# A change to a kernel

A Trainium2 kernel in raw Bass. Each change is traced through the code before it is run; then its result is given, and at the end why.

## The inputs

From the reference program:

~~~python
kernel_name = 'mk_adaln_ffn_d1_seqx_r8_f12fe8'
~~~

The reference program's inputs, by name, type and shape:

~~~text
x: float32 [4, 256, 128]
fside_16xSxS_0: float32 [16, 256, 256]
cond_64: float32 [4, 64]
mask_BxS_bk0: bool [4, 256]
L0_cond_g_in: float32 [128]
L0_cond_null_attn_bias: float32 [16]
L0_cond_Wq: float32 [128, 1024]
L0_cond_Wkv: float32 [128, 128]
L0_cond_Wo: float32 [1024, 128]
L0_cond_g_out: float32 [128]
L0_ffn_w_q: float32 [1024, 128]
L0_ffn_w_k: float32 [256, 128]
L0_ffn_w_v: float32 [256, 128]
L0_ffn_w_o: float32 [128, 1024]
L0_ffn_g1: float32 [128]
L0_ffn_g2: float32 [128]
L0_ffn_w_gate: float32 [8, 128]
L0_ffn_w1: float32 [8, 448, 128]
L0_ffn_w3: float32 [8, 448, 128]
L0_ffn_w2: float32 [8, 128, 448]
~~~

## The kernel

This version passes the check below. Parts that the changes do not touch are left out, as marked.

~~~python
from contextlib import ExitStack
import numpy as np
import concourse.bass as bass
from concourse import mybir
F32 = mybir.dt.float32
F32R = mybir.dt.float32r
BF16 = mybir.dt.bfloat16
U8 = mybir.dt.uint8
ALU = mybir.AluOpType
ACT = mybir.ActivationFunctionType
AX = mybir.AxisListType
P = 128
# ... lines 13 to 16 left out
def build(nc, x, bias, cond, mask, g_in, null_bias, Wq, Wkv, Wo, g_out, w_q, w_k, w_v, w_o,
          g1, g2, w_gate, w1, w3, w2, rope_tok, rope_feat, out, dbg=None):
    B, N, D = x.shape
    T = B * N // P
    NT = B * N
    DH = cond.shape[1]
    HA = bias.shape[0]
    PAIRS_A = HA // 2
    HB = w_q.shape[0] // D
    KVH = w_k.shape[0] // D
# ... lines 27 to 32 left out
    WG0 = T * E
    assert (B, N, D, DH) == (4, 256, P, 64) and FG == 7 and 2 * TAIL == P
    ctx = ExitStack()
    with ctx:
# ... lines 37 to 44 left out
        gout_b = sb("gout_b", [P, D])
        nk_b = sb("nk_b", [P, DH])
        vn_b = sb("vn_b", [P, DH])
        vn_c = sb("vn_c", [P, 1])
        nb_b = sb("nb_b", [P, HA])
        mask_u = sb("mask_u", [P, B, N], U8)
        x_sb = sb("x_sb", [P, T, D])
        xh = sb("xh", [P, T, D])
        xnT = sb("xnT", [P, NT])
        stats = sb("stats", [P, T, 6])
        mv = sb("mv", [P, T, 2])
        rstd = sb("rstd", [P, T])
        minus_half = sb("minus_half", [P, T])
        wkv_sb = sb("wkv_sb", [P, 2 * DH])
# ... lines 59 to 63 left out
        v_sb = sb("v_sb", [P, T, DH])
        wq_full = sb("wq_full", [P, HA * DH])
        u_sb = sb("u_sb", [P, HA])
        snull = sb("snull", [P, T, HA])
# ... lines 68 to 78 left out
        y_sb = sb("y_sb", [P, T, D])
        ssq = sb("ssq", [P, T])
# ... lines 81 to 94 left out
        kv_sb = sb("kv_sb", [P, T, 2 * KVH, D])
        k_rot = sb("k_rot", [P, T, KVH, D])
# ... lines 97 to 106 left out
        lg = sb("lg", [P, T, E])
        lgm = sb("lgm", [P, T])
        gates = px[0][:].rearrange("p k c -> p (k c)")
        above = gates[:, 0:512].rearrange("p (t e f) -> p t e f", t=T, e=E)
        equal = gates[:, 512:1024].rearrange("p (t e f) -> p t e f", t=T, e=E)
        below = sb("below", [P, E, E])
        rank = sb("rank", [P, T, E])
        rw = sb("rw", [P, T, E])
        rsm = sb("rsm", [P, T])
        hx = wq_full[:].rearrange("p (t d) -> p t d", t=T)
# ... lines 117 to 134 left out
        def ev(name):
            if name not in sems:
                sems[name] = sem(name)
            return sems[name]
        s_x, s_small, s_wkv, s_wqf, s_wo, s_mask = (sem(n) for n in
# ... lines 140 to 182 left out
            b = (0, 4, 4, 6)[order(kv, half)]
            return ps[:, b:b + 2, :].rearrange("p b (t g c) -> p (b t) g c", t=2, g=2)
        def key_bank(o):
            return 7 if o else 0
        def q_bank(f, k):
            return ((6, 7), (6, 2), (2, 4), (5, 4))[f][k] if f < 4 else 7
        W_KINDS = ((0, HB), (HB, 2 * KVH), (HB + 2 * KVH, HB))
        W_SLOTS = (tuple(range(3, 13)) + (14,), (13, 15) + tuple(range(16, 23)) + (24, 26),
                   (23, 25) + tuple(range(27, 35)) + (36,))
        W_ORDER = sorted((slot, kind, step) for kind in range(3) for step, slot in enumerate(W_SLOTS[kind]))
        W_PLACE = {(kind, step): n for n, (_, kind, step) in enumerate(W_ORDER)}
        def positive(n):
            return not isinstance(n, int) or n > 0
        def load13(eng, n):
            for j, w in enumerate((w1, w3)):
                both = w[bass.ts(n, 2)]
                whole = both[:, 0:FULL * P, :].rearrange("e (c p) d -> p e c d", p=P)
                for e in range(2):
                    eng.dma_start(w13[n][:, j * FG + 4 * e:j * FG + 4 * e + FULL, :], whole[:, e]).then_inc(ev(f"w13_in_{n}"), 16)
                    eng.dma_start(w13[n][e * TAIL:(e + 1) * TAIL, j * FG + FULL, :], both[e, FULL * P:FFN, :]).then_inc(ev(f"w13_in_{n}"), 16)
        def load2(eng, n):
            src = w2[bass.ts(n, 2)].rearrange("e (r a) f -> (e r) (a f)", a=2)
            eng.dma_start(w2_at[n % 2], src).then_inc(ev(f"w2_in_{n}"), 16)
        LOADS_13 = 8 * 16
        @block.sync
# ... lines 208 to 214 stand in the diff
                sp.dma_start(mask_u[DH * h:DH * h + 1], mask.partition_broadcast(1)).then_inc(s_mask, 16)
            for n, (dst, src) in enumerate([
                    (wraw[:, 0:HB, :], w_q.rearrange("(h p) d -> p h d", p=P)),
                    (wraw[:, HB:HB + KVH, :], w_k.rearrange("(h p) d -> p h d", p=P)),
                    (wraw[:, HB + KVH:HB + 2 * KVH, :], w_v.rearrange("(h p) d -> p h d", p=P)),
                    (wraw[:, HB + 2 * KVH:GB, :], w_o.rearrange("p (h d) -> p h d", d=D)),
                    (g1_c[:], g1.rearrange("(d o) -> d o", o=1)),
                    (g2_c[:], g2.rearrange("(d o) -> d o", o=1)),
                    (cs_tok[:], rope_tok.rearrange("(i p) a d -> p i a d", p=P)),
                    (cs_feat[:], rope_feat),
# ... lines 225 to 230 stand in the diff
            sp.dma_start(sq_swap[half:P, :], q_stat[0:half, 2, 0:HB]).then_inc(ev("scales_swapped"), 16)
            sp.wait_ge(ev("wo_turned"), 1)
            load13(sp, 0)
            sp.wait_ge(ev("k_turned"), KVH * 2)
            load2(sp, 0)
            sp.wait_ge(ev("ints13"), 1)
            load13(sp, 1)
            sp.wait_ge(ev("mixed_b"), UNITS_B)
            load2(sp, 1)
            load13(sp, 2)
            sp.wait_ge(ev("w2_turned"), 2)
            load2(sp, 2)
            sp.wait_ge(ev("ints13"), 2)
            load13(sp, 3)
            sp.wait_ge(ev("w2_turned"), 4)
            load2(sp, 3)
            tiles_of_out = out.rearrange("b (i p) d -> p (b i) d", p=P)
            for h in range(2):
                half = slice(h * (T // 2), (h + 1) * (T // 2))
                sp.wait_ge(ev("added_1"), E - 1 + h)
                sp.dma_start(tiles_of_out[:, half, :], hx[:, half, :]).then_inc(s_out, 16)
            sp.wait_ge(s_out, 32)
        @block.gpsimd
        def _(pool):
            pool.memset(masked[:], 0.0).then_inc(ev("mask_zeroed"), 1)
# ... lines 256 to 272 left out
            def inverse_root(dst, mean, n):
                pool.tensor_scalar(dst, mean, EPS, None, ALU.add).then_inc(ev("eps_added"), 1)
                roots[0] += 1
                pool.wait_ge(ev("eps_added"), roots[0])
                return pool.tensor_tensor(dst, dst, minus_half[:, 0:n], ALU.pow)
            def root_of_variance(half):
                hs = slice(half * 4, half * 4 + 4)
                pool.wait_ge(ev("ln2_stats"), half + 1)
                inverse_root(rstd[:, hs], mv[:, hs, 1], 4).then_inc(ev("ln2_root"), 1)
            def root_of_squares(name, half):
                hs = slice(half * 4, half * 4 + 4)
                pool.wait_ge(ev(name + "_sum"), half + 1)
                inverse_root(rstd[:, hs], ssq[:, hs], 4).then_inc(ev(name + "_root"), 1)
            for half in range(2):
                hs = slice(half * 4, half * 4 + 4)
                pool.wait_ge(s_dve0, 8 * half + 8)
                inverse_root(rstd[:, hs], mv[:, hs, 1], 4).then_inc(ev("rstd_ready"), 1)
            def mask_bias(hp, i):
# ... lines 291 to 294 left out
                pool.tensor_tensor(b, b, causal[:].unsqueeze(1).to_broadcast([P, 2, P]), ALU.add).then_inc(ev(f"bias{i}_masked"), 1)
# ... lines 296 to 314 left out
            def rope_sum(p, hd):
# ... lines 316 to 319 left out
                pool.tensor_tensor(qrT[p % 3][:, hd, :], qa[f % 2][:], qb[f % 2][:], ALU.add).then_inc(ev("q_summed"), 1)
# ... lines 321 to 333 left out
            def key_products(kv, half):
                pool.wait_ge(ev("k_dequantised"), order(kv, half) + 1)
                h = D // 2
                ts = slice(half * 4, half * 4 + 4)
# ... lines 338 to 348 left out
            def key_sum(kv, half):
                ts = slice(half * 4, half * 4 + 4)
# ... lines 351 to 353 left out
                pool.tensor_tensor(kr, kr, r, ALU.add).then_inc(ev("k_ready"), 1)
            def split(name, half, done):
                pool.wait_ge(ev(name), half * 2 + 2)
                cols = slice(half * HALF, (half + 1) * HALF)
                pool.tensor_tensor(x_lo[:, cols], xnT[:, cols], x_hi[:, cols].bitcast(F32), ALU.subtract).then_inc(ev(done), 1)
            root_of_variance(0)
            root_of_squares("rms1", 0)
            root_of_variance(1)
            split("xn1_ready", 0, "x_split")
            root_of_squares("rms1", 1)
            pool.wait_ge(ev("rms1_scaled"), 8)
            rope_sum(0, 0)
            pool.wait_ge(ev("kv_ints"), 1)
            rope_sum(0, 1)
            key_products(0, 0)
            key_sum(0, 0)
            rope_sum(1, 0)
            rope_sum(1, 1)
            for n in range(UNITS_B):
                if n:
                    normalise_b(n - 1)
                if n // 2 + 2 < 2 * PAIRS_B:
                    rope_sum(n // 2 + 2, n % 2)
                if n == 0:
                    split("xn1_ready", 1, "x_split")
                if n in (2, 6, 10):
                    keys = {2: (1, 0), 6: (0, 1), 10: (1, 1)}[n]
                    key_products(*keys)
                    key_sum(*keys)
                if n == 11:
                    scale13(0)
# ... lines 385 to 393 stand in the diff
            for n in range(2, E // 2):
                scale2(n)
# ... lines 396 to 412 stand in the diff
            for half in range(2):
                act.wait_ge(s_pe0, 4 * half + 4)
                act.activation(xnT[:, half * HALF:(half + 1) * HALF], ps[:, half, :], ACT.Copy,
                               scale=gin_c[:, 0:1]).then_inc(s_act0, 1)
            def exps(hp, u):
                i, bh, W = unit(u)
                act.wait_ge(s_max, hp * 4 + u + 1)
                for k in range(4):
                    ins = act.activation(px[u][:, k, 0:W + 1], px[u][:, k, 0:W + 1], ACT.Exp, bias=negm[u][:, k:k + 1], scale=-1.0,
                                         accum_out=sums[u][:, k:k + 1])
                ins.then_inc(s_exp, 1)
            def turned_copy(hp, u):
                act.wait_ge(s_turn, hp * 4 + u + 1)
                if not (hp * 4 + u < 2):
                    act.wait_ge(s_pv, hp * 4 + u - 1)
                act.activation(pt[u % 2][:, 0:4, :], ps[:, 4, :].rearrange("p (k c) -> p k c", k=4), ACT.Copy).then_inc(s_pta, 1)
            def mix_copy(hp, u):
                i, bh, W = unit(u)
                if not bh and not alone(hp, u):
                    return
                act.wait_ge(s_pv, hp * 4 + u + 1)
                n = 1 if alone(hp, u) else 2
                first = 2 * bh if alone(hp, u) else 0
                dst = oT[:, hp, :].rearrange("p (b i c) -> p b i c", b=B, i=2)[:, first:first + 2 * n, i, :]
                act.activation(dst, ps[:, 6, first * P:(first + 2 * n) * P].rearrange("p (b c) -> p b c", c=P), ACT.Identity,
                               bias=vn_c[:, 0:1]).then_inc(s_oev, 1)
# ... lines 439 to 443 left out
            def load_bias(hp, i):
                src = bias[bass.ts(hp, 2), i * P:(i + 1) * P, 0:(i + 1) * P].rearrange("h q k -> q h k")
                act.dma_start(bias_sb[i][:], src).then_inc(s_bias1 if i else s_bias0, 16)
# ... lines 447 to 456 left out
                act.wait_ge(ev("w_chain"), len(W_ORDER))
                g = HB + (hp - 5) * 4 + u
                act.activation(wraw[:, g, :], wraw[:, g, :], ACT.Copy, scale=q_stat[:, 2, g:g + 1]).then_inc(ev("w_dequantised"), 1)
            def pair(hp, last=False):
                for u in range(4):
                    after(mix_copy, hp, u, 4)
                    after(turned_copy_a, hp, u, 3)
                    if u == 3 and not last:
                        q_copy(hp + 1, 0)
                    after(exps, hp, u, 1)
                    scale_weights(hp * 4 + u)
                    if 5 <= hp < 5 + (GB - HB) // 4:
                        dequantise_b(hp, u)
                    if u == 0 and hp:
                        load_bias(hp, 0)
                    if last:
                        continue
                    if u == 2:
                        load_bias(hp + 1, 1)
                    if u == 3:
                        q_copy(hp + 1, 1)
            def turned_copy_a(hp, u):
                if u < 2:
                    turned_copy(hp, u)
            q_copy(0, 0)
            act.wait_ge(s_pe0, 10)
            act.activation(keys, ps[:, 2:4, :].rearrange("p b c -> p (b c)"), ACT.Copy, scale=float(DH) ** -0.5).then_inc(s_act0, 1)
            q_copy(0, 1)
            pair(0)
            for hp in range(1, PAIRS_A - 1):
                pair(hp)
            pair(PAIRS_A - 1, last=True)
            exps(PAIRS_A - 1, 3)
            mix_copy(PAIRS_A - 1, 0)
            for u in range(1, 4):
                turned_copy_a(PAIRS_A - 1, u)
                mix_copy(PAIRS_A - 1, u)
            halves = [slice(4 * h, 4 * h + 4) for h in range(2)]
            def square_sums(name, half):
                act.wait_ge(ev(name + "_y"), half + 1)
                for t in range(4 * half, 4 * half + 4):
                    ins = act.activation(squares[:, t * D:(t + 1) * D], y_sb[:, t, :], ACT.Square, scale=float(D) ** -0.5,
                                         accum_out=ssq[:, t:t + 1])
                ins.then_inc(ev(name + "_sum"), 1)
            def transposed_copy(half, bank, gain, done):
                cols = slice(half * HALF, (half + 1) * HALF)
                for dst in (xnT, x_hi):
                    act.activation(dst[:, cols], ps[:, bank, :], ACT.Copy, scale=gain[:, 0:1]).then_inc(ev(done), 1)
            act.wait_ge(ev("wq_turned"), 1)
            turned = ps[:, 4, :].bitcast(BF16).rearrange("p (h c) -> p h c", h=HB)
            act.activation(wqT[:], turned, ACT.Copy).then_inc(ev("wqT_ready"), 1)
            half = P // 2
            act.activation(wqrT[:, :, 0:half], turned[:, :, half:P], ACT.Copy).then_inc(ev("wqT_ready"), 1)
            act.activation(wqrT[:, :, half:P], turned[:, :, 0:half], ACT.Copy).then_inc(ev("wqT_ready"), 1)
            act.wait_ge(ev("wkv_turned"), 1)
            act.activation(wkvT[:], ps[:, 5, :], ACT.Copy).then_inc(ev("wkvT_ready"), 1)
# ... lines 513 to 518 left out
            def scale_kv(kv, half):
                act.wait_ge(ev("kv_inverse"), order(kv, half) + 1)
                for t in range(4):
                    for g in range(2):
                        dst = kv_sb[:, half * 4 + t, g * KVH + kv, :]
                        src = kv_psum(kv, half)[:, t, g, :] if order(kv, half) == 0 else dst
                        ins = act.activation(dst, src, ACT.Copy, scale=kv_stat[:, 3, kv, half, t * 2 + g:t * 2 + g + 1])
                ins.then_inc(ev("kv_scaled"), 1)
            def dequantise_kv(kv, half):
                act.wait_ge(ev("kv_ints"), order(kv, half) + 1)
                for g in range(2):
                    for t in range(4):
                        dst = kv_sb[:, half * 4 + t, g * KVH + kv, :]
                        ins = act.activation(dst, dst, ACT.Copy, scale=kv_stat[:, 2, kv, half, t * 2 + g:t * 2 + g + 1])
                    ins.then_inc(ev(("k_dequantised", "v_dequantised")[g]), 1)
# ... lines 534 to 544 left out
            scale_kv(0, 0)
            copy_kv(0, 1)
            dequantise_kv(0, 0)
            copy_kv(1, 1)
            copy_keys(0, 0)
            scale_kv(1, 0)
            def exps_b(n):
                i, half, hp, W, u = unit_b(n)
                act.wait_ge(ev("max_b"), n + 1)
                if n >= 4:
                    act.wait_ge(ev("turned_b"), n - 3)
                for k in range(4):
                    src = ps[:, k // 2, (k % 2) * W:(k % 2 + 1) * W] if i else ps[:, 2, k * W:(k + 1) * W]
                    ins = act.activation(px[u][:, k, 0:W], src, ACT.Exp, bias=negm[u][:, k:k + 1],
                                         accum_out=sums[u][:, k:k + 1])
                ins.then_inc(ev("exp_b"), 1)
            def turned_copy_b(n):
                if 4 in banks_b(n):
                    act.wait_ge(ev("turned_b"), n + 1)
                    if n >= 2:
                        act.wait_ge(ev("mixed_b"), n - 1)
                    act.activation(pt[n % 2][:, 0:4, :], ps[:, 4, :].rearrange("p (k c) -> p k c", k=4), ACT.Copy).then_inc(ev("copied_act_b"), 1)
            def mix_copy_b(n):
                i, half, hp, W, u = unit_b(n)
                act.wait_ge(ev("mixed_b"), n + 1)
                for hd in range(2):
                    dst = oT[:, 2 * hp + hd, :].rearrange("p (b i c) -> p b i c", b=B, i=2)[:, 2 * half:2 * half + 2, i, :]
                    ins = act.activation(dst, ps[:, 6, hd * 2 * P:(hd + 1) * 2 * P].rearrange("p (b c) -> p b c", b=2), ACT.Copy)
                ins.then_inc(ev("mix_copied_b"), 1)
            for n in range(UNITS_B):
                if n >= 3:
# ... lines 576 to 587 stand in the diff
            exps_b(last)
            mix_copy_b(last - 3)
            turned_copy_b(last - 2)
            square_sums("rms2", 0)
            mix_copy_b(last - 2)
            turned_copy_b(last - 1)
            mix_copy_b(last - 1)
            act.wait_ge(ev("wg_turned"), 1)
            act.activation(wgT[:], ps[:, 7, WG0:WG0 + E], ACT.Copy).then_inc(ev("wgT_ready"), 1)
            act.wait_ge(ev("rms2_turned"), 1)
            transposed_copy(0, 0, g2_c, "hn_ready")
            mix_copy_b(last)
            def copy13(n, part):
                act.wait_ge(ev("w13_turned"), 2 * n + part + 1)
                act.activation(w13T[n % 2][part], ps[:, 4 + part, :].bitcast(BF16)[:, 0:FG * P].rearrange("p (g c) -> p g c", c=P),
                               ACT.Copy).then_inc(ev("w13T_ready"), 1)
            def dequantise2(n, groups):
                if groups[0] == 0:
                    act.wait_ge(ev("ints2"), n + 1)
                for g in groups:
                    ins = act.activation(w2r[n][:, g, :], w2r[n][:, g, :], ACT.Copy, scale=st[n % 2][:, 2, 2 * FG + g:2 * FG + g + 1])
                if groups[-1] == FG - 1:
                    ins.then_inc(ev("w2_dequantised"), 1)
            def copy2(n, part):
                act.wait_ge(ev("w2_turned"), 2 * n + part + 1)
                natural = w2T[n % 2].rearrange("p c (r a) -> p c a r", a=2)
                if part == 0:
                    src = ps[:, 4, :].rearrange("p (c a e r) -> p e c a r", c=2, a=2, e=2)
                    for e in range(2):
                        ins = act.activation(natural[:, 4 * e:4 * e + 2], src[:, e], ACT.Copy)
                else:
                    src = ps[:, 5, 0:2 * P].rearrange("p (a e r) -> p e a r", a=2, e=2)
                    act.activation(natural[:, 2:FG:4], src, ACT.Copy)
# ... lines 621 to 665 left out
        def _(dve):
# ... lines 667 to 670 left out
            for half in range(2):
                if half:
                    dve.wait_ge(ev("second_half_of_x"), 16)
                else:
                    dve.wait_ge(s_x, 16)
                for t in range(half * 4, half * 4 + 4):
                    m0(dve.bn_stats(stats[:, t, :], x_sb[:, t, :]))
                for t in range(half * 4, half * 4 + 4):
                    dve.wait_ge(s_dve0, half * 4 + t + 1)
                    m0(dve.bn_aggr(mv[:, t, :], stats[:, t, :]))
            dve.wait_ge(s_wkv, 16)
            m0(dve.tensor_copy(wkk[:, 0:DH], wkv_sb[:, 0:DH]))
            m0(dve.tensor_copy(wkk[:, DH:P], wkv_sb[:, 0:DH]))
            for half in range(2):
                dve.wait_ge(ev("rstd_ready"), half + 1)
                for t in range(half * 4, half * 4 + 4):
                    m0(dve.tensor_scalar(xh[:, t, :], x_sb[:, t, :], mv[:, t, 0:1], rstd[:, t:t + 1], ALU.subtract, ALU.mult))
            dve.wait_ge(ev("null_key_in"), 16)
            dve.wait_ge(s_wqf, 16)
            prod = oT[:, 0, :]
            m0(dve.tensor_tensor(prod.rearrange("p (h c) -> p h c", h=HA), wq_full[:].rearrange("p (h c) -> p h c", h=HA),
                                 nk_b[:].unsqueeze(1).to_broadcast([P, HA, DH]), ALU.mult))
            dve.wait_ge(s_dve0, 27)
            m0(dve.tensor_reduce(u_sb[:], prod.rearrange("p (h c) -> p h c", h=HA), AX.X, ALU.add))
            dve.wait_ge(s_mask, 32)
            dve.wait_ge(ev("mask_zeroed"), 2)
            for h in range(2):
# ... lines 698 to 704 stand in the diff
            dve.wait_ge(s_dve0, 31)
            def values():
                dve.wait_ge(s_pe0, 13)
                m0(dve.tensor_tensor(v_sb[:], ps[:, 4:6, :].rearrange("p b (t c) -> p (b t) c", c=P)[:, :, DH:P],
                                     vn_b[:].unsqueeze(1).to_broadcast([P, T, DH]), ALU.subtract))
            def null_scores(hp, i, bh):
                return snull[:].rearrange("p (b i) h -> p b i h", i=2)[:, 2 * bh:2 * bh + 2, i, bass.ts(hp, 2)]
            def add(hp, u):
                i, bh, W = unit(u)
                if hp:
                    dve.wait_ge(s_turn, hp * 4 + u - 3)
                dve.tensor_reduce(px[u][:, :, W].rearrange("p (h b) -> p b h", b=2), null_scores(hp, i, bh).unsqueeze(3), AX.X, ALU.max)
                dve.wait_ge(s_scored, hp * 4 + u + 1)
                dve.wait_ge(ev(f"bias{i}_masked"), hp + 1)
                k = u % 2
                for hd in range(2):
                    for b2 in range(2):
                        n = 2 * hd + b2
                        ins = dve.tensor_tensor_reduce(px[u][:, n, 0:W], ps[:, 2 * k + hd, b2 * W:(b2 + 1) * W], bias_sb[i][:, hd, :],
                                                       -1.0, -MASKED, ALU.add, ALU.min, lowest[u][:, n:n + 1])
                ins.then_inc(s_added, 1)
            def rowmax(hp, u):
                i, bh, W = unit(u)
                dve.wait_ge(s_added, hp * 4 + u + 1)
                dve.tensor_tensor(negm[u][:].rearrange("p (h b) -> p b h", b=2), lowest[u][:].rearrange("p (h b) -> p b h", b=2),
                                  null_scores(hp, i, bh), ALU.min).then_inc(s_max, 1)
# ... lines 731 to 740 left out
            def pair(hp, last=False):
                for u in range(4):
                    after(turned_copy, hp, u, 3)
                    weight_step(hp * 8 + 2 * u)
                    add(hp, u)
# ... lines 746 to 750 left out
            def levels(st, done, count, step):
# ... lines 752 to 756 left out
                step(dve.tensor_scalar(st(4), st(4), MAGIC, MAGIC, ALU.add, ALU.min))
                step(dve.tensor_scalar(st(4), st(4), MAGIC - QMAX, None, ALU.max))
                return dve.tensor_scalar(st(5), st(4), -MAGIC, QMAX, ALU.add, ALU.add)
            def weight_step(slot):
# ... lines 761 to 766 left out
                at = slice(first_group, first_group + n)
                dst = wraw[:, at, :] if kind else wint[:]
# ... lines 769 to 789 left out
                elif i == 6:
                    ins = dve.tensor_scalar(first, first, MAGIC, MAGIC, ALU.add, ALU.min)
                elif i == 7:
                    ins = dve.tensor_scalar(first, first, MAGIC - QMAX, None, ALU.max)
                elif i == 8:
                    ins = dve.tensor_scalar(last, first, -MAGIC, QMAX, ALU.add, ALU.add)
                elif i == 9:
                    dve.wait_ge(ev("w_scaled"), sum(k[1] for k in W_KINDS[:kind + 1]) // 4)
                    ins = dve.scalar_tensor_tensor(out=w, in0=w, scalar=MAGIC, in1=wide(first), op0=ALU.add, op1=ALU.max)
                else:
                    ins = dve.scalar_tensor_tensor(out=dst, in0=w, scalar=-MAGIC, in1=wide(last), op0=ALU.add, op1=ALU.min)
# ... lines 801 to 813 left out
            def normalise_rms(name, half):
                dve.wait_ge(ev(name + "_root"), half + 1)
                hs = slice(half * 4, half * 4 + 4)
                for t in range(half * 4, half * 4 + 4):
                    dve.tensor_scalar(xh[:, t, :], y_sb[:, t, :], rstd[:, t:t + 1], None, ALU.mult).then_inc(ev(name + "_scaled"), 1)
# ... lines 819 to 824 left out
                    return a.rearrange("p (t g) -> p t g", g=2).unsqueeze(3).to_broadcast([P, 4, 2, D]) if wide else a
                return st
            def kv_max(kv, half, step):
                o = order(kv, half)
                if o:
                    dve.wait_ge(ev("kv_copied"), o)
                else:
                    dve.wait_ge(ev("kv_product"), 1)
                src = kvf(kv, half) if o else kv_psum(kv, half)
                dve.tensor_reduce(kv_st(kv, half)(0).rearrange("p (t g) -> p t g", g=2), src, AX.X, ALU.max)
            def kv_min(kv, half, step):
                src = kvf(kv, half) if order(kv, half) else kv_psum(kv, half)
                step(dve.tensor_reduce(kv_st(kv, half)(1).rearrange("p (t g) -> p t g", g=2), src, AX.X, ALU.min))
                levels(kv_st(kv, half), ev("kv_inverse"), order(kv, half) + 1, step)
            def output_psum(t):
                return ps[:, 7, t * P:(t + 1) * P] if t < T // 2 else ps[:, t // 2, (t % 2) * P:(t % 2 + 1) * P]
            def normalise_output(half):
                hs = slice(half * 4, half * 4 + 4)
                for t in range(half * 4, half * 4 + 4):
                    dve.wait_ge(s_wod, max(4, t // 2 * 2 + 2))
                    src = output_psum(t)
                    link(dve.bn_stats(stats[:, t, :], src))
                    ins = dve.bn_aggr(mv[:, t, :], stats[:, t, :])
                ins.then_inc(ev("ln2_stats"), 1)
                dve.wait_ge(ev("ln2_root"), half + 1)
                for t in range(half * 4, half * 4 + 4):
                    src = output_psum(t)
                    ins = dve.tensor_scalar(xh[:, t, :], src, mv[:, t, 0:1], rstd[:, t:t + 1], ALU.subtract, ALU.mult)
                link(ins)
                dve.tensor_tensor(y_sb[:, hs, :], xh[:, hs, :], gout_b[:].unsqueeze(1).to_broadcast([P, 4, D]),
                                  ALU.mult).then_inc(ev("rms1_y"), 1)
            def kv_low(kv, half, step):
                dve.wait_ge(ev("kv_scaled"), order(kv, half) + 1)
                w = kvf(kv, half)
                step(dve.scalar_tensor_tensor(out=w, in0=w, scalar=MAGIC, in1=kv_st(kv, half, True)(4), op0=ALU.add, op1=ALU.max))
            def kv_ints(kv, half, step):
                w = kvf(kv, half)
                dve.scalar_tensor_tensor(out=w, in0=w, scalar=-MAGIC, in1=kv_st(kv, half, True)(5),
                                         op0=ALU.add, op1=ALU.min).then_inc(ev("kv_ints"), 1)
            def rope_q(p, hd, k):
                f = p * 2 + hd
                h = 2 * (p % PAIRS_B) + hd
                dst, scale = ((qa, q_stat[:, 2, h:h + 1]), (qb, sq_swap[:, h:h + 1]))[k]
                dve.wait_ge(ev("q_product_b"), 2 * f + k + 1)
                if f >= 2:
                    dve.wait_ge(ev("q_summed"), f - 1)
                if f == 0 and k:
                    dve.wait_ge(ev("scales_swapped"), 32)
                bank = q_bank(f, k)
                dve.scalar_tensor_tensor(out=dst[f % 2][:].rearrange("p (b c) -> p b c", b=2),
                                         in0=ps[:, bank, :].rearrange("p (b c) -> p b c", b=2), scalar=scale,
                                         in1=cs_feat[:, k, :].unsqueeze(1).to_broadcast([P, 2, N]),
                                         op0=ALU.mult, op1=ALU.mult).then_inc(ev("q_rotated"), 1)
            def rowmax_b(n):
                i, half, hp, W, u = unit_b(n)
                dve.wait_ge(ev("scored_b"), n + 1)
                if i:
                    src = ps[:, 0:2, :].rearrange("p h (b c) -> p h b c", b=2)
                else:
                    src = ps[:, 2, :].rearrange("p (h b c) -> p h b c", h=2, b=2)
                dve.tensor_reduce(negm[u][:].rearrange("p (h b) -> p h b", h=2), src,
# ... lines 886 to 906 left out
            def max2(n):
                dve.wait_ge(ev(f"w2_in_{n}"), 16)
                dve.tensor_reduce(st[n % 2][:, 0, 2 * FG:3 * FG], w2r[n], AX.X, ALU.max)
            def min2(n):
                link(dve.tensor_reduce(st[n % 2][:, 1, 2 * FG:3 * FG], w2r[n], AX.X, ALU.min))
            def levels_c(n, groups):
# ... lines 913 to 922 left out
                link(dve.tensor_scalar(row(4), row(4), MAGIC, MAGIC, ALU.add, ALU.min))
                link(dve.tensor_scalar(row(4), row(4), MAGIC - QMAX, None, ALU.max))
                dve.tensor_scalar(row(5), row(4), -MAGIC, QMAX, ALU.add, ALU.add).then_inc(ev("levels"), 1)
            def low13(n):
                dve.wait_ge(ev("scaled13"), n + 1)
                link(dve.scalar_tensor_tensor(out=w13[n], in0=w13[n], scalar=MAGIC, in1=wide13(n, 4), op0=ALU.add, op1=ALU.max))
            def ints13(n):
# ... lines 930 to 932 left out
                dve.scalar_tensor_tensor(out=i13[:], in0=w13[n], scalar=-MAGIC, in1=wide13(n, 5),
                                         op0=ALU.add, op1=ALU.min).then_inc(ev("ints13"), 1)
            def low2(n):
                dve.wait_ge(ev("scaled2"), n + 1)
                link(dve.scalar_tensor_tensor(out=w2r[n], in0=w2r[n], scalar=MAGIC, in1=wide2(n, 4), op0=ALU.add, op1=ALU.max))
            def ints2(n):
                dve.wait_ge(ev("levels"), n + 2)
                dve.scalar_tensor_tensor(out=w2r[n], in0=w2r[n], scalar=-MAGIC, in1=wide2(n, 5),
                                         op0=ALU.add, op1=ALU.min).then_inc(ev("ints2"), 1)
            normalise_output(0)
            normalise_rms("rms1", 0)
            normalise_output(1)
            kv_max(0, 0, link)
            rope_q(0, 0, 0)
            rope_q(0, 0, 1)
            normalise_rms("rms1", 1)
            kv_min(0, 0, link)
            rope_q(0, 1, 0)
            rope_q(0, 1, 1)
            kv_low(0, 0, link)
            kv_ints(0, 0, link)
            for hd in range(2):
                for k in range(2):
                    rope_q(1, hd, k)
            kv_max(1, 0, link)
            kv_min(1, 0, link)
            def add_o(half, bank):
# ... lines 960 to 967 stand in the diff
                more = n // 2 + 2 < 2 * PAIRS_B
                if more:
                    rope_q(n // 2 + 2, n % 2, 0)
                rowmax_b(n)
                if more:
                    rope_q(n // 2 + 2, n % 2, 1)
                if n:
                    invert_b(n - 1)
                for work, a, b in between.get(n, []):
                    work(a, b, link)
                if n == 10:
                    max13(0)
                if n == 11:
# ... lines 981 to 991 stand in the diff
            last = UNITS_B - 1
            invert_b(last)
            add_o(0, 3)
            turned_copy_b(last - 2)
            turned_copy_b(last - 1)
            normalise_rms("rms2", 0)
            turned_copy_b(last)
            low2(0)
            ints2(0)
            def route(half, part):
                hs = slice(half * 4, half * 4 + 4)
                l, g, r = lg[:, hs, :], rw[:, hs, :], rank[:, hs, :]
                over, tied = above[:, hs], equal[:, hs]
                if part == 0:
                    dve.wait_ge(ev("logits"), half + 1)
                    dve.tensor_copy(l, ps[:, 7 - 3 * half, 0:4 * E].rearrange("p (t e) -> p t e", e=E)).then_inc(ev("logits_copied"), 1)
                    dve.wait_ge(ev("logits_copied"), half + 1)
                    link(dve.tensor_reduce(lgm[:, hs], l, AX.X, ALU.max, negate=True))
                    dve.tensor_tensor(l, l, lgm[:, hs].unsqueeze(2).to_broadcast([P, 4, E]), ALU.add).then_inc(ev("logits_shifted"), 1)
                if part == 1:
                    dve.wait_ge(ev("gates_exp"), half + 1)
                    dve.wait_ge(ev("b_const"), 2)
                    mine = l.unsqueeze(3).to_broadcast([P, 4, E, E])
                    other = l.unsqueeze(2).to_broadcast([P, 4, E, E])
                    dve.tensor_tensor(over, other, mine, ALU.is_gt)
                    link(dve.tensor_tensor(tied, other, mine, ALU.is_equal))
                    link(dve.tensor_tensor(tied, tied, below[:].unsqueeze(1).to_broadcast([P, 4, E, E]), ALU.mult))
                    link(dve.tensor_tensor(over, over, tied, ALU.add))
                    link(dve.tensor_reduce(r, over, AX.X, ALU.add))
                if part == 2:
                    link(dve.scalar_tensor_tensor(out=g, in0=r, scalar=2.0, in1=l, op0=ALU.is_lt, op1=ALU.mult))
                    link(dve.tensor_reduce(rsm[:, hs], g, AX.X, ALU.add))
                    link(dve.reciprocal(rsm[:, hs], rsm[:, hs]))
                    link(dve.tensor_tensor(g, g, rsm[:, hs].unsqueeze(2).to_broadcast([P, 4, E]), ALU.mult))
            route(0, 0)
            max13(1)
            route(0, 1)
            route(0, 2)
            min13(1)
            add_o(1, 6)
            def scale_up(n):
                s = n % FG
                dve.wait_ge(ev("up_product"), n + 1)
                dve.wait_ge(ev("gate_ready"), n + 1)
                if n >= NBUF:
                    dve.wait_ge(ev("down"), n - NBUF + 1)
                dve.scalar_tensor_tensor(out=up[n % NBUF], in0=ps[:, 2 * (n % 2) + 1, :],
                                         scalar=st[n // (2 * FG) % 2][:, 2, FG + s:FG + s + 1], in1=gate[n % NBUF],
                                         op0=ALU.mult, op1=ALU.mult).then_inc(ev("up_ready"), 1)
# ... lines 1041 to 1047 stand in the diff
                    dve.wait_ge(ev("added_1"), first - 1)
                dve.wait_ge(ev("down"), first * FG + (FG if e else FULL + 1))
                for t in range(4):
                    tile = half * 4 + t
                    ins = dve.scalar_tensor_tensor(out=hx[:, tile, :], in0=ps[:, 6 + e, t * P:(t + 1) * P],
                                                   scalar=rw[:, tile, 2 * q + e:2 * q + e + 1], in1=hx[:, tile, :],
                                                   op0=ALU.mult, op1=ALU.add)
                ins.then_inc(ev(f"added_{e}"), 1)
            for q in range(E // 2):
                late = 3 if q == 0 else 2
                for i in range(2 * FG):
                    scale_up(q * 2 * FG + i)
                    if q == 0 and i == 0:
                        max2(1)
                    if q == 0 and i == 1:
                        min2(1)
                        normalise_rms("rms2", 1)
                    if q == 0 and i in (5, 7):
                        route(1, i // 2 - 2)
                    if q == 0 and i == 8:
                        route(1, 2)
                    if q and i == 0:
                        add_expert(q - 1, 1, 0)
                    if q and i == 2:
                        add_expert(q - 1, 1, 1)
                    if i == 6:
# ... lines 1074 to 1076 left out
                    if q + 1 < E // 2:
                        if i == (1 if q == 0 else 0):
                            levels_c(q + 1, slice(0, 3 * FG))
# ... lines 1080 to 1087 left out
                    if q + 2 < E // 2:
# ... lines 1089 to 1092 left out
                        if i == (13 if q == 0 else 11):
                            max2(q + 2)
# ... lines 1095 to 1099 left out
        def _(pe):
            pe.wait_ge(s_ident, 2)
            for t in range(T):
# ... lines 1103 to 1110 left out
            def scores(hp, u):
# ... lines 1112 to 1116 left out
                for hd in range(2):
                    r = slice(hd * DH, (hd + 1) * DH)
# ... lines 1119 to 1121 left out
                for b2 in range(2):
                    for hd in range(2):
                        r = slice(hd * DH, (hd + 1) * DH)
# ... lines 1125 to 1146 left out
            def mix(hp, u):
# ... lines 1148 to 1155 left out
                for b2 in range(2):
                    for jt in range(i + 1):
                        for hd in range(2):
                            t = 2 * (2 * bh + b2) + jt
                            at = 2 * bh + b2
                            ins = pe.matmul(ps[hd * DH:(hd + 1) * DH, 6, at * P:(at + 1) * P], v_sb[:, t, :],
# ... lines 1162 to 1179 left out
            def early_output(t, pairs):
                for hp in pairs:
                    if t == 0 and hp == 0:
                        pe.wait_ge(s_wo, 16)
                        pe.wait_ge(s_qev, PAIRS_A * 2)
                        z = slice(32, 64)
# ... lines 1186 to 1191 left out
            def values():
                pe.wait_ge(s_wkv, 16)
                for t in range(T):
# ... lines 1195 to 1207 left out
            for t in range(T):
# ... lines 1209 to 1238 left out
            for t in range(T // 2, T):
# ... lines 1240 to 1259 left out
            def queries_b(p, hd, k):
# ... lines 1261 to 1268 left out
                cols, w = slice(half * HALF, (half + 1) * HALF), (wqT, wqrT)[k]
# ... lines 1270 to 1395 left out
            def turn2(n, part):
# ... lines 1397 to 1403 left out
                if part:
                    for a in range(2):
                        for e in range(2):
                            r = slice(e * TAIL, (e + 1) * TAIL)
# ... lines 1408 to 1415 left out
            def hidden(n):
                q, half, s = n // (2 * FG), n // FG % 2, n % FG
                cols = slice(half * HALF, (half + 1) * HALF)
# ... lines 1419 to 1432 left out
            def down(n):
# ... lines 1434 to 1437 left out
                if n == 0:
                    pe.wait_ge(ev("rms2_y"), 2)
# ... lines 1440 to 1447 left out
                for t in range(4):
                    cols = slice(t * P, (t + 1) * P)
# ... lines 1450 to 1452 left out
                    elif s == FULL:
                        for e in range(2):
                            r = slice(e * TAIL, (e + 1) * TAIL)
# ... lines 1456 to 1466 left out
            for t in range(4, T):
# ... lines 1468 to 1522 left out
~~~

## The check

Each version is built for the chip and then run in the instruction-level simulator with its race detector on. The run must end, and the outputs must be finite and agree with the reference within bounds. A version can fail by a data race, a semaphore race, a deadlock, NaN or inf, wrong values, a read of memory that it has not written, or a refusal by the build. The simulator fills memory that was never written with NaN and refuses most reads of bytes that still belong to an earlier tile.

## Change 1, to the kernel above

~~~diff
--- before.py
+++ after.py
@@ -208,7 +208,6 @@
         def _(sp):
             tiles_of_x = x.rearrange("b (i p) d -> p (b i) d", p=P)
             sp.dma_start(x_sb[:, 0:T // 2, :], tiles_of_x[:, 0:T // 2, :]).then_inc(s_x, 16)
-            sp.dma_start(x_sb[:, T // 2:T, :], tiles_of_x[:, T // 2:T, :]).then_inc(ev("second_half_of_x"), 16)
             sp.dma_start(wkv_sb[:], Wkv).then_inc(s_wkv, 16)
             sp.dma_start(wq_full[:], Wq).then_inc(s_wqf, 16)
             for h in range(2):
@@ -225,6 +224,10 @@
                     (wg[:], w_gate)]):
                 sp.dma_start(dst, src).then_inc(ev("b_in"), 16)
             sp.dma_start(wo_sb[:], Wo.rearrange("(c p) d -> p c d", p=P)).then_inc(s_wo, 16)
+            for dst, src in ((vn_c[0:DH, :], cond[1].rearrange("(d o) -> d o", o=1)),
+                             (vn_c[DH:P, :], cond[1].rearrange("(d o) -> d o", o=1)),
+                             (gout_b[:], g_out.partition_broadcast(P))):
+                sp.dma_start(dst, src).then_inc(ev("late_small_in"), 16)
             sp.wait_ge(ev("w_chain"), W_PLACE[0, 3] + 1)
             half = P // 2
             sp.dma_start(sq_swap[0:half, :], q_stat[half:P, 2, 0:HB]).then_inc(ev("scales_swapped"), 16)
@@ -385,9 +388,14 @@
             normalise_b(UNITS_B - 1)
             root_of_squares("rms2", 0)
             scale2(0)
+            def residual(half):
+                hs = slice(half * 4, half * 4 + 4)
+                pool.wait_ge(ev("rms2_y"), half + 1)
+                pool.tensor_tensor(hx[:, hs, :], y_sb[:, hs, :], x_sb[:, hs, :], ALU.add).then_inc(ev("hx_ready"), 1)
             split("hn_ready", 0, "hn_split")
+            residual(0)
+            residual(1)
             root_of_squares("rms2", 1)
-            pool.tensor_tensor(hx, y_sb[:], x_sb[:], ALU.add).then_inc(ev("hx_ready"), 1)
             scale2(1)
             scale13(1)
             split("hn_ready", 1, "hn_split")
@@ -396,17 +404,15 @@
                 scale13(n)
         @block.scalar
         def _(act):
+            act.dma_start(x_sb[:, T // 2:T, :], x.rearrange("b (i p) d -> p (b i) d", p=P)[:, T // 2:T, :]).then_inc(ev("second_half_of_x"), 16)
             act.dma_start(gin_c[:], g_in.rearrange("(d o) -> d o", o=1)).then_inc(ev("gain_in"), 16)
             act.dma_start(nk_b[:], cond[0].partition_broadcast(P)).then_inc(ev("null_key_in"), 16)
+            for dst, src in ((nb_b[:], null_bias.partition_broadcast(P)),
+                             (vn_b[:], cond[1].partition_broadcast(P))):
+                act.dma_start(dst, src).then_inc(s_small, 16)
             for i in (1, 0):
                 act.dma_start(bias_sb[i][:], bias[0:2, i * P:(i + 1) * P, 0:(i + 1) * P].rearrange("h q k -> q h k")).then_inc(
                     s_bias1 if i else s_bias0, 16)
-            for dst, src in ((nb_b[:], null_bias.partition_broadcast(P)),
-                             (vn_b[:], cond[1].partition_broadcast(P)),
-                             (vn_c[0:DH, :], cond[1].rearrange("(d o) -> d o", o=1)),
-                             (vn_c[DH:P, :], cond[1].rearrange("(d o) -> d o", o=1)),
-                             (gout_b[:], g_out.partition_broadcast(P))):
-                act.dma_start(dst, src).then_inc(s_small, 16)
             act.wait_ge(s_ident, 1)
             act.activation(warm[:], identf[:, 0:1], ACT.Exp)
             act.wait_ge(ev("gain_in"), 16)
@@ -576,12 +582,12 @@
                     turned_copy_b(n - 3)
                 if n >= 4:
                     mix_copy_b(n - 4)
-                if n in (3, 7):
-                    scale_kv(n // 7, 1)
                 if n:
                     exps_b(n - 1)
-                if n in (1, 5, 9):
-                    dequantise_kv(*{1: (1, 0), 5: (0, 1), 9: (1, 1)}[n])
+                if n in (4, 8):
+                    scale_kv(n // 8, 1)
+                if n in (2, 6, 10):
+                    dequantise_kv(*{2: (1, 0), 6: (0, 1), 10: (1, 1)}[n])
                 if n in (3, 7, 11):
                     copy_keys(*{3: (1, 0), 7: (0, 1), 11: (1, 1)}[n])
             last = UNITS_B - 1
@@ -698,7 +704,7 @@
                 r = slice(DH * h, DH * h + 1)
                 m0(dve.tensor_scalar(masked[r, :], mask_u[r].rearrange("p b n -> p (b n)"), -1.0, -MASKED, ALU.add, ALU.mult))
             dve.wait_ge(s_pe0, 11)
-            dve.wait_ge(s_small, 16 * 5)
+            dve.wait_ge(s_small, 16 * 2)
             m0(dve.scalar_tensor_tensor(out=snull[:], in0=ps[:, 6, 0:T * HA].rearrange("p (t h) -> p t h", h=HA),
                                         scalar=-float(DH) ** -0.5, in1=nb_b[:].unsqueeze(1).to_broadcast([P, T, HA]),
                                         op0=ALU.mult, op1=ALU.subtract))
@@ -960,8 +966,8 @@
                 dve.wait_ge(ev("o_product"), half * 4 + 4)
                 y = y_sb[:, half * 4:half * 4 + 4, :]
                 dve.tensor_tensor(y, ps[:, bank, :].rearrange("p (t d) -> p t d", d=D), y, ALU.add).then_inc(ev("rms2_y"), 1)
-            between = {0: [(kv_low, 1, 0), (kv_ints, 1, 0)], 1: [(kv_max, 0, 1)], 2: [(kv_min, 0, 1)], 3: [(kv_low, 0, 1)], 4: [(kv_ints, 0, 1)],
-                       5: [(kv_max, 1, 1)], 6: [(kv_min, 1, 1)], 7: [(kv_low, 1, 1)], 8: [(kv_ints, 1, 1)]}
+            between = {0: [(kv_low, 1, 0)], 1: [(kv_ints, 1, 0)], 2: [(kv_max, 0, 1)], 3: [(kv_min, 0, 1)], 5: [(kv_low, 0, 1), (kv_ints, 0, 1)],
+                       6: [(kv_max, 1, 1)], 7: [(kv_min, 1, 1)], 9: [(kv_low, 1, 1), (kv_ints, 1, 1)]}
             for n in range(UNITS_B):
                 if n >= 3:
                     turned_copy_b(n - 3)
@@ -981,11 +987,11 @@
                     min13(0)
                     levels_c(0, slice(0, 2 * FG))
                 if n == 12:
+                    max2(0)
+                if n == 13:
                     low13(0)
-                if n == 13:
+                if n == 14:
                     ints13(0)
-                if n == 14:
-                    max2(0)
                 if n == 15:
                     min2(0)
                     levels_c(0, slice(2 * FG, 3 * FG))
@@ -1041,7 +1047,7 @@
             def add_expert(q, half, e):
                 first = q * 2 + half
                 if q == 0 and e == 0:
-                    dve.wait_ge(ev("hx_ready"), 1)
+                    dve.wait_ge(ev("hx_ready"), 2)
                 if e:
                     dve.wait_ge(ev("added_0"), first + 1)
                 elif q:
~~~

### Trace

1. The hunks, in order.
 - sync: the DMA of the second half of `x_sb` leaves SP. After `wo_sb`, three DMAs are added (two halves of `vn_c`, and `gout_b`), each incrementing `late_small_in` by 16.
 - gpsimd: the single add into `hx` becomes `residual(0)` and `residual(1)`, placed before `root_of_squares("rms2", 1)`. `hx_ready` now totals 2.
 - scalar: the DMA of x's second half comes first. `nb_b` and `vn_b` move ahead of the bias loads on `s_small`. `vn_c` and `gout_b` leave `s_small`.
 - scalar B loop: `exps_b(n-1)` now precedes `scale_kv`, which runs at n = 4, 8. `dequantise_kv` runs at 2, 6, 10.
 - vector: the `s_small` threshold goes from 80 to 32. `between` is respread. `max2(0)` moves to n = 12, `low13(0)` to 13, `ints13(0)` to 14. `add_expert` waits for `hx_ready` 2.

2. Second half of x. The ACT DMA adds 16 to `second_half_of_x`, and `dve.wait_ge(ev("second_half_of_x"), 16)` precedes `bn_stats` of tile 4. The slice and the rearrangement are the same as before, and the first half keeps `s_x`. A DMA from ACT is legal. The order holds by the semaphore.

3. `s_small`. Its increments are now two DMAs, 32 in all, and the wait is `16 * 2`. Only the full sum meets it, so both have landed. `nb_b` is read by the `snull` instruction right after. `vn_b` is read in `values()`, later on the same vector queue. Both reads are covered.

4. `vn_c` and `gout_b`. Which wait covers their reads now? Before the change all five DMAs counted to 80, and vector waited for 80 before the `snull` write. Everything derived from `snull` was therefore ordered after the landing of `vn_c` and `gout_b`. After the change that wait covers only `nb_b` and `vn_b`.

5. Reader of `vn_c`: `mix_copy` on ACT, `act.activation(dst, ..., ACT.Identity, bias=vn_c[:, 0:1])`. Its wait is `act.wait_ge(s_pv, hp * 4 + u + 1)`. For hp = 0 the first unit that does not return early needs `s_pv` of 1 or 2. `s_pv` reports attention products on PE. The chain behind it is `turned_copy`, `exps`, `s_max`, `s_added`, `snull`, then `s_small` at 32. None of these printed links waits for `late_small_in`.

6. Could a wait on `late_small_in` stand in an omitted line? The diff adds this semaphore's increments and no wait on it. If an unchanged omitted line had already waited for these increments, nothing printed in the earlier version would have supplied them, and that version passed. A prior wait fed by other, omitted increments is conceivable, but it would not count these three DMAs exactly. No wait was added.

7. Could another semaphore of SP's queue order them? The DMAs come after `wo_sb` (`s_wo`, waited by PE at 16). The Trainium skill's page "DMA: Bandwidth & Descriptors" says that completion is not FIFO per issuing engine, and that the ordering available is the completion semaphore. `s_wo` is also an earlier DMA, which says nothing of a later one. `scales_swapped` is raised by DMAs issued later on SP, but neither their issue nor their completion waits for `vn_c` to land. `rope_q(0, 0, 1)` waits for `scales_swapped`, long after the first `mix_copy` in any case. So the DMA write of `vn_c` and the ACT read have no edge.

8. Reader of `gout_b`: `normalise_output` on vector, in `dve.tensor_tensor(y_sb[:, hs, :], xh[:, hs, :], gout_b...)`. Its waits are `s_wod`, `ln2_root` and its `link`s. `s_wod` follows PE's output products, which need `wo_sb` and `oT`. None of these counts the `gout_b` DMA. In time it will have landed long before, yet nothing orders it. A second unordered pair.

9. Timing in the simulator. SP issues the x half, `wkv`, `wq`, two masks, the B weight loads and `wo`, and only then `vn_c`. The first `mix_copy` follows layer norm, projections, scores and softmax, so the data has probably landed. If not, the bias would be a read of unwritten bytes. The race detector looks at ordering and needs no bad value.

10. `residual`. `residual(0)` waits for `rms2_y` 1 and `residual(1)` for 2; `add_o` gives one increment per half. Can `residual(1)` block? `add_o(1, 6)` comes after `route(0, ...)` on vector, which needs the logits of half 0, hence `hn_ready` of half 0. The split of half 0 is issued before both residuals. `root_of_squares("rms2", 1)` waited already for a sum that depends on `rms2_y` 2, so the blocking point is no stricter. `add_expert` for q = 0 waits for 2, both halves. It closes.

11. KV respread, order 2, which is (0, 1). `kv_max` at n = 2 and `kv_min` at n = 3 on vector give inverse levels. ACT at n = 4 does `exps_b(3)`, whose `max_b` 4 comes from `rowmax_b(3)`, then `scale_kv(0, 1)`. Vector at n = 5 runs `kv_low` and `kv_ints`: before them `invert_b(4)` needs `exp_b` 5, which ACT gives at n = 5 after that scale. ACT at n = 6 dequantises, and Pool at n = 6 waits for `k_dequantised` 3. No cycle shows.
 The first trip: `kv_low(1, 0)` at 0, `kv_ints` at 1, dequantise at 2, Pool's keys at 2.
 The last: max 6, min 7, scale 8, low and ints 9, dequantise 10, Pool 10. Consistent.
 Between `kv_low` and `kv_ints` the `link` step in `kv_low` remains.

12. `max2(0)` at n = 12 waits for `w2_in_0`, issued once `k_turned` reaches `KVH * 2`. Pool's (1, 1) keys fall at n = 10 and ACT copies keys at 11. PE's exact slot for the turn is in omitted lines, so the closing line cannot be shown. `min2(0)` at 15 still follows `max2(0)`, and `ints13(0)` follows `low13(0)` with its link.

13. Weighing. The missing wait on `late_small_in` exists on every schedule: `vn_c` is met first, in the first `mix_copy`, and `gout_b` later. The possible cycle of step 12 comes much later and has no evidence. The forecast is a data race between SP's DMA into `vn_c` and ACT's bias read, with a read of unwritten bytes as the less likely form.

Verdict before the run: it fails with a data race (chance of passing: 4 in 100).

### Result

The version failed with a data race.

~~~text
RaceCondition: Single-core race (core 0)
READ(vn_c) without proper synchronization with prior op WRITE(vn_c) that updates late_small_in to 16, but this READ only waited on late_small_in >= 0. The prior op is SDMA packets on HWDGE queue of SP (qSPDynamicHW) engines 0,1,2,3,4,5,6,7,8,9,10,11,12,13,14,15 (#15 on engine 0).
Prior Instruction I-67 :  SP DMACopy out=[dt.float32@vn_c_set:[[1, 64], [1, 1]]] in=[dt.float32@in_cond_64_set+64:[[1, 64], [1, 1]]] queue=qSPDynamicHW mode=Copy oob_is_err=True cce_op=AluOpType.bypass single_packet=False ant_dge_precooked=False  update:S[late_small_in]+=16
Current Instruction I-462 : ACT Activation wait:S[values_mixed]>=2 out=[dt.float32@oT_set+128:[[8192, 128], [256, 4], [1, 128]]] in=[dt.float32@ps_set+3072:[[4096, 128], [1, 512]], dt.float32@vn_c_set:[[1, 128], [1, 1]], 1, 0] func=ActivationFunctionType.Identity  update:S[mix_copied]++1
~~~

## Trying a fix

Steps 4 to 8 found this fault. The first DMA into `vn_c` is I-67, which updates `late_small_in` to 16; the `mix_copy` activation I-462 waited only for `values_mixed` 2, hence `late_small_in >= 0`. Both readers, `gout_b`'s included, need a wait for the full 48.

~~~diff
--- before.py
+++ after.py
@@ -438,4 +438,6 @@
                     return
                 act.wait_ge(s_pv, hp * 4 + u + 1)
+                if hp == 0:
+                    act.wait_ge(ev("late_small_in"), 16 * 3)
                 n = 1 if alone(hp, u) else 2
                 first = 2 * bh if alone(hp, u) else 0
@@ -858,4 +860,6 @@
                     ins = dve.tensor_scalar(xh[:, t, :], src, mv[:, t, 0:1], rstd[:, t:t + 1], ALU.subtract, ALU.mult)
                 link(ins)
+                if half == 0:
+                    dve.wait_ge(ev("late_small_in"), 16 * 3)
                 dve.tensor_tensor(y_sb[:, hs, :], xh[:, hs, :], gout_b[:].unsqueeze(1).to_broadcast([P, 4, D]),
                                   ALU.mult).then_inc(ev("rms1_y"), 1)
~~~

Three DMAs give 48, so the wait proves that all have landed; later reads on each queue follow its first wait. SP issues them before its first wait for `w_chain`, so neither new wait can close a cycle. What remains is a fault hidden behind the race: an unprinted reader or `s_small` wait, or the respread KV steps and `max2(0)` against PE's unprinted order. The earlier orders traced close, so passing is the likelier result. Chance of passing: 79 in 100.

The patched version passed the check.

The run confirms that the waits for 48 end the reported race; it was not made on a chip. The patch cures the fault and keeps every hunk. "Both readers, `gout_b`'s included, need a wait" is stronger than shown: the ACT wait likely orders the `gout_b` read already, through `oT` and `s_wod`, though the PE lines are left out. The vector wait makes that order direct; no run tested it alone.

## Why change 1 failed

A DMA's data is ordered by its full completion count, as the Trainium skill's page "DMA: Bandwidth & Descriptors" has it. Before the change, `dve.wait_ge(s_small, 16 * 5)` gave that order to the bias read through `snull`, the softmax and the mixing.

On a chip nothing guarantees that `vn_c` has landed, so a late DMA would give a stale bias. The long chain before the read makes that unlikely (not run).

The trace in hindsight. The forecast was right, by the right cause. Steps 4 to 6 decided it: old count 80, new count 32, three DMAs counted by no wait.

Step 7 is false in "neither their issue nor their completion waits for `vn_c` to land". The skill's DMA page says a semaphore increment lands only after every earlier write from that SDMA engine, and these 64-partition DMAs use all 16. This rescues nothing, since `rope_q` waits for `scales_swapped` after the reads concerned.

Step 8's `gout_b` pair was not reported, as the run stopped at `vn_c`; the patched version adds a wait for it. Steps 10 and 12 rested on left-out PE lines, and step 11 on the unprinted `order` and `invert_b`; the pass settles their deadlock doubts in the simulator.

To carry over. When DMAs move to a new semaphore and an old threshold is lowered, list every reader of each moved buffer, including readers on other engines that the old wait ordered only through a chain, and find the wait that now counts that DMA, directly or through a chain.
